# A change to a kernel

A Trainium2 kernel in raw Bass. Each change is traced through the code before it is run; then its result is given, and at the end why.

## The inputs

From the reference program:

~~~python
kernel_name = 'mk_adaln_d1_jaxref_r8_9ac680'
_drawn_inputs = setup_inputs
def setup_inputs(seed: int=0):
    np.random.seed(seed)
    _w = jnp.asarray
    def _L0_attn_setup():
        import jax, jax.numpy as jnp
        import numpy as np
        B, S, D = (1, 512, 128)
        H, W = (16, 64)
        HD = D // H
        key = jax.random.key(seed)
        k1, k2, k3 = jax.random.split(key, 3)
        x = jax.random.normal(k1, (B, S, D), dtype=jnp.float32)
        w_qkv = jax.random.normal(k2, (D, 3 * D), dtype=jnp.float32) * 0.02
        w_out = jax.random.normal(k3, (D, D), dtype=jnp.float32) * 0.02
        return {'x': x, 'w_qkv': w_qkv, 'w_out': w_out}
    _L0_attn_in = _L0_attn_setup()
    def _L0_ffn_setup():
        import jax, jax.numpy as jnp
        import numpy as np
        DIM = 128
        HID = 352
        E = 8
        TOPK = 2
        B, S = (4, 128)
        key = jax.random.key(seed)
        k_x, k_g, k1, k2, k3 = jax.random.split(key, 5)
        scale_d = 1.0 / np.sqrt(DIM)
        scale_h = 1.0 / np.sqrt(HID)
        return {'x': jax.random.normal(k_x, (B, S, DIM), dtype=jnp.float32), 'Wg': jax.random.normal(k_g, (E, DIM), dtype=jnp.float32) * scale_d, 'W1': jax.random.normal(k1, (E, HID, DIM), dtype=jnp.float32) * scale_d, 'W3': jax.random.normal(k3, (E, HID, DIM), dtype=jnp.float32) * scale_d, 'W2': jax.random.normal(k2, (E, DIM, HID), dtype=jnp.float32) * scale_h}
    _L0_ffn_in = _L0_ffn_setup()
    _L0_c = _w((lambda *s: np.random.randn(*s).astype(np.float32) * 0.05)(8, 128))
    _L0_wmod = _w((lambda *s: np.random.randn(*s).astype(np.float32) * 0.05)(128, 6 * 128) * 128 ** (-0.5))
    _d = {'L0_attn_x': _L0_attn_in['x'], 'L0_attn_w_qkv': _L0_attn_in['w_qkv'], 'L0_attn_w_out': _L0_attn_in['w_out'], 'L0_ffn_Wg': _L0_ffn_in['Wg'], 'L0_ffn_W1': _L0_ffn_in['W1'], 'L0_ffn_W3': _L0_ffn_in['W3'], 'L0_ffn_W2': _L0_ffn_in['W2'], 'L0_c': _L0_c, 'L0_wmod': _L0_wmod}
    _x0 = _d['L0_attn_x']
    _d['L0_attn_x'] = jax.random.normal(jax.random.fold_in(jax.random.key(seed), 1), (8, 256, 128), dtype=_x0.dtype)
    del _x0
    return _d
def setup_inputs(seed=0):
    import zlib
    import numpy as np
    out = dict(_drawn_inputs(seed))
    spreads = {}
    factors = {'L0_attn_w_qkv': 8.0, 'L0_attn_w_out': 8.0}
    for name, (base, spread) in spreads.items():
        noise = np.random.default_rng([zlib.crc32(name.encode()), seed]).standard_normal(out[name].shape)
        drawn = base * np.exp(spread * noise) if base else spread * noise
        out[name] = jnp.asarray(drawn.astype(out[name].dtype))
    for name, factor in factors.items():
        out[name] = (out[name] * factor).astype(out[name].dtype)
    return out
~~~

## The kernel

This version passes the check below. Parts that the changes do not touch are left out, as marked.

~~~python
from contextlib import ExitStack
import concourse.bass as bass
from concourse import mybir
F32 = mybir.dt.float32
BF16 = mybir.dt.bfloat16
I32 = mybir.dt.int32
U32 = mybir.dt.uint32
ALU = mybir.AluOpType
ACT = mybir.ActivationFunctionType
AX_X = mybir.AxisListType.X
P = 128
B, S, D = 8, 256, 128
H, W = 16, 64
# ... lines 14 to 16 left out
NT = B * S // P
TOKENS = B * S
# ... lines 19 to 22 left out
N_EARLY = (COUNTED * TOPK * S - E * (P - 1)) // P
N_LATE = N_SLOTS - N_EARLY
PARTS = B
PART = NT // PARTS
# ... lines 27 to 31 left out
LANE = 40
WIN = W + S
# ... lines 34 to 46 left out
N_CF = _columns(CF, [("ident", P), ("headmask", H), ("iota8", E), ("base8", E), ("tokid", 2 * NT),
                     ("padrow", PAY), ("half", NT)])
N_CR = _columns(CR, [("steps", E * NT), ("tri8", E * E), ("slot", N_LATE * E), ("region", E), ("fours", N_LATE // 4)])
N_CB = _columns(CB, [("ident", P), ("before", P), ("ones", P), ("region", E), ("late", 4 * W), ("none", 4 * W)])
CB_USED = CB["late"][0] + W
def build(nc, x, c_t, wqkv, wout, wmod, wg_t, we, cf, cr, cb, out):
# ... lines 53 to 55 left out
    with ExitStack() as ctx:
        def sb(name, shape, dt=F32):
            return ctx.enter_context(nc.sbuf_tensor(name, shape, dt))
        def sem(name):
            return ctx.enter_context(nc.semaphore(name))
        pairs = [ctx.enter_context(nc.psum_tensor(f"pair{i}", [P, 1024], F32)) for i in range(4)]
        bank = [pairs[i // 2][:, (i % 2) * 512:(i % 2) * 512 + 512] for i in range(8)]
        X, Y, Z = pairs[0], pairs[1], pairs[2]
        Z0, Z1, M0, M1 = bank[4], bank[5], bank[6], bank[7]
# ... lines 65 to 68 left out
        cf_sb = sb("cf_sb", [P, N_CF])
# ... lines 70 to 72 left out
        wqkv_sb = sb("wqkv_sb", [P, 3 * D])
        wout_sb = sb("wout_sb", [P, D])
        wmod_sb = sb("wmod_sb", [P, 6 * D])
# ... lines 76 to 80 left out
        mod_t = sb("mod_t", [P, 2 * B])
        mod_s = sb("mod_s", [B, 4 * D])
        mod_a = sb("mod_a", [B, 2, D])
        mod_b = sb("mod_b", [B, 2, D])
        mod_bc = sb("mod_bc", [P, B * 4 * D])
        quadmask = sb("quadmask", [P, 4])
        perm_o = sb("perm_o", [P, RCOLS])
        x_all = sb("x_all", [P, NT, D])
        stats = sb("stats", [P, NT, 6])
        mv = sb("mv", [P, NT * 2])
        veps = sb("veps", [P, NT])
        rstd = sb("rstd", [P, NT])
        normed = sb("normed", [P, 2, D])
        h_t = sb("h_t", [P, WIN])
        q_sb = sb("q_sb", [P, S])
        qm = [sb(f"qm{i}", [P, 4, S]) for i in range(2)]
        km = [sb(f"km{i}", [P, 4, WIN]) for i in range(2)]
        k_sb = [sb(f"k_sb{i}", [P, WIN]) for i in range(2)]
        v_lane = [sb(f"v_lane{i}", [P, 4 * H, LANE]) for i in range(2)]
# ... lines 100 to 117 left out
        top_v = sb("top_v", [P, NT, TOPK])
# ... lines 119 to 126 left out
        cmp_e = sb("cmp_e", [1, E, NT])
# ... lines 128 to 148 left out
        fin_y = sb("fin_y", [P, NT, TOPK, D])
        fin_b = sb("fin_b", [P, NT, D])
        ex = sb("ex", [P, NT])
        exd = sb("exd", [P, NT])
        w_hi = sb("w_hi", [P, NT])
        w_lo = sb("w_lo", [P, NT])
        def cf_(name, rows=P):
            a, z = CF[name]
            return cf_sb[0:rows, a:z]
# ... lines 158 to 163 left out
        ident, ident_b, headmask = cf_("ident"), cb_("ident"), cf_("headmask")
        ones_b = cb_("ones")
        late = cb_sb[:, CB["late"][0]:CB["late"][0] + W]
        nd_high = nd[:, :, :, :].rearrange("p s j i -> p (s j i)").bitcast(BF16).rearrange(
            "p (s j i h) -> p s j i h", s=4, j=4, h=2)
        def group(t, j):
            return t[32 * j:32 * j + 32]
        def half(t, i):
            return t[64 * i:64 * i + 64]
        def mod(b, which):
            return mod_bc[:, (b * 4 + which) * D:(b * 4 + which + 1) * D]
        def x_tile(t):
# ... lines 176 to 181 stand in the diff
        ld_o = sem("ld_o")
        ld_x = sem("ld_x")
        ld_e = sem("ld_e")
        mod_out = sem("mod_out")
        mod_in = sem("mod_in")
        silu_done = sem("silu_done")
        idle_ready = sem("idle_ready")
# ... lines 189 to 194 stand in the diff
        quad_ready = sem("quad_ready")
        perm_ready = sem("perm_ready")
        s_done = sem("s_done")
        max_x = sem("max_x")
        max_y = sem("max_y")
        rest_ready = sem("rest_ready")
        nd_ready = sem("nd_ready")
        t_done = sem("t_done")
# ... lines 203 to 208 left out
        var_ready = sem("var_ready")
        rstd_ready = sem("rstd_ready")
        normed_ready = sem("normed_ready")
        nt_done = sem("nt_done")
        ht_ready = sem("ht_ready")
        qk_done = sem("qk_done")
        q_copied = sem("q_copied")
        k_copied = sem("k_copied")
# ... lines 217 to 222 stand in the diff
        sums_inverted = sem("sums_inverted")
        on_ready = sem("on_ready")
        ont_done = sem("ont_done")
        ont_copied = sem("ont_copied")
        woutg_ready = sem("woutg_ready")
        y_done = sem("y_done")
        x2_ready = sem("x2_ready")
        stats2_ready = sem("stats2_ready")
# ... lines 231 to 249 left out
        dve_link = sem("dve_link")
# ... lines 251 to 282 left out
        def finish_part(eng, i):
            part = slice(PART * i, PART * i + PART)
            gb = mod(i, 3).unsqueeze(1).to_broadcast([P, PART, D])
            eng.tensor_tensor(fin_b[:, part, :], fin_b[:, part, :], gb, ALU.mult).then_inc(gated_part[i], 1)
            eng.wait_ge(gated_part[i], 1)
            eng.tensor_tensor(fin_b[:, part, :], fin_b[:, part, :], x_all[:, part, :], ALU.add).then_inc(part_done[i], 1)
# ... lines 289 to 292 left out
        WARM = (8, 5)
# ... lines 294 to 305 left out
                step(s, s % 4, [c for c, d in STAGES if s + d >= 0], lambda at: aside(s + 2, at))
            with eng.Fori(1, n) as k:
                for r in range(4):
                    step(k * 4 + (LOOPED + r), (LOOPED + r) % 4, [c for c, _ in STAGES], lambda at: None)
            for r in range(4):
                step(n * 4 + (LOOPED + r), (LOOPED + r) % 4, [c for c, d in STAGES if d < 3 - r], lambda at: None)
        def after(s, n):
            return not isinstance(s, int) or s >= n
# ... lines 314 to 327 stand in the diff
            sp.dma_start(wg_sb[:, :], wg_t).then_inc(ld_o, 16)
            sp.dma_start(cr_sb[:, :], cr).then_inc(ld_o, 16)
            sp.wait_ge(mod_done, 1)
            sp.dma_start(mod_rows, mod_s[:, :]).then_inc(mod_out, 16)
            sp.wait_ge(mod_out, 16)
            sp.dma_start(mod_bc[:, :], mod_rows.rearrange("b n -> (b n)").partition_broadcast(P)).then_inc(mod_in, 16)
            sp.dma_start(we_sb[:, :], we).then_inc(ld_e, 16)
            def load(s, r):
                if after(s, 4):
                    sp.wait_ge(xt_done, s - 3)
                    sp.wait_ge(ix_ready, s - 3)
                row = sp.value_load(table[0:1, bass.ds(s, 1)], min_val=0, max_val=N_ROWS - P)
                sp.dma_start(xt_in[r][:, :], routed[bass.ds(row, P), :]).then_inc(xt_loaded[r], 16)
            sp.wait_ge(table_ready, 1)
            for r in range(2):
                sp.wait_ge(scattered[r], 16 + 64 * ((COUNTED + 1 - r) // 2))
            for s in range(N_EARLY):
                load(s, s % 4)
            sp.wait_ge(table_ready, 2)
            sp_pads = [e for e in range(E) if e not in ACT_PADS]
            for e in sp_pads:
                pad(sp, e, padded[0])
            sp.wait_ge(padded[0], 16 * len(sp_pads))
            sp.wait_ge(padded[1], 16 * len(ACT_PADS))
            for r in scattered:
                sp.wait_ge(r, 16 + 64 * (B // 2))
            n_fours = late_fours(sp)
            with sp.Fori(N_EARLY // 4, n_fours + N_EARLY // 4) as k:
                for r in range(4):
                    load(k * 4 + r, r)
            for r in range(4):
                sp.wait_ge(y_out[r], n_fours * 16 + 4 * N_EARLY)
            rv = ranked.rearrange("(t p k) d -> p t (k d)", k=TOPK, p=P)
            for i in range(PARTS):
                part = slice(PART * i, PART * (i + 1))
                sp.dma_start(fin_y[:, part, :, :].rearrange("p t k d -> p t (k d)"),
                             rv[:, part, :]).then_inc(fin_in[i], 16)
            ov = out.rearrange("b (a p) d -> p (b a) d", p=P)
            for i in range(PARTS):
                part = slice(PART * i, PART * (i + 1))
                sp.wait_ge(part_done[i], 1)
                sp.dma_start(ov[:, part, :], fin_b[:, part, :]).then_inc(fin_out, 16)
            sp.wait_ge(fin_out, 16 * PARTS)
        @block.tensor
        def _(pe):
            mm = pe.matmul
# ... lines 374 to 383 stand in the diff
                mm(M0[:, S:2 * S], wqkv_sb[:, D:2 * D], h_t[:, W:WIN], start=True, stop=True).then_inc(qk_done, 1)
            def project_v():
                for c in range(4):
                    last = mm(M1[:, c * P:(c + 1) * P], h_t[:, c * W:c * W + 2 * W], wqkv_sb[:, 2 * D:3 * D],
                              start=True, stop=True)
                last.then_inc(v_done, 1)
            def scores(g):
                b, pair = g // 2, g % 2
                par = b % 2
                if g >= 2:
                    pe.wait_ge(exp_x, g - 1)
                if g >= 1:
                    pe.wait_ge(max_y, g)
                for n in range(2):
                    for a in range(2):
                        for i in range(2):
                            sv = S_BANKS[2 * i + n].rearrange("p (s k) -> p s k", s=4)
# ... lines 401 to 411 stand in the diff
                        last = mm(half(S_BANKS[j], a), group(q_sb, j)[:, c * W:c * W + W],
                                  group(km[par], j)[:, :, c * W:c * W + 2 * W], start=False, stop=True,
                                  skip_group_check=True)
                last.then_inc(s_done, 1)
            def neg_max_t(g):
                pe.wait_ge(nd_ready, g + 1)
                for quad in range(4):
                    last = mm(M1[:, quad * P:quad * P + P], nd_high[:, quad, :, :, 1].rearrange("p j i -> p (j i)"), ident_b, start=True, stop=True)
                last.then_inc(t_done, 1)
            def scores_t(g):
                b, pair = g // 2, g % 2
# ... lines 423 to 430 left out
                if pair == 0 and b >= 2:
                    pe.wait_ge(h2t_copied, b - 1)
                if pair == 1 and b >= 1:
                    pe.wait_ge(ont_copied, b)
                if pair == 0:
                    pe.wait_ge(qm_ready, b + 1)
                for j in range(4):
                    mm(F_BANKS[j], group(ones_b, j), group(negt, j), start=True, stop=False, skip_group_check=True)
                for a in range(2):
                    c = 2 * pair + a
                    for j in range(4):
                        fv = F_BANKS[j].rearrange("p (s q) -> p s q", s=4)
                        mm(fv[:, :, a * W:(a + 1) * W], group(k_sb[par], j)[:, c * W:c * W + 2 * W],
                           group(qm[par], j)[:, :, c * W:(c + 1) * W], start=False, stop=False, skip_group_check=True)
                for n in range(2):
                    for i in range(2):
                        fv = F_BANKS[2 * i + n].rearrange("p (s q) -> p s q", s=8)
                        one = half(ident_b, i)[:, 64 * i:64 * i + 64].unsqueeze(1).to_broadcast([W, 8, W])
                        last = mm(half(fv, 1), half(late, i), one, start=False, stop=True, skip_group_check=True)
                last.then_inc(f_done, 1)
            def pv(g):
                b, pair = g // 2, g % 2
# ... lines 453 to 455 left out
                for quad in range(4):
                    for a in range(2):
                        c = 2 * pair + a
                        at = (quad // 2) * P + a * W
                        low = HD * (1 - quad % 2)
                        for j in range(4):
                            last = mm(group(Z0, j)[:, at:at + W], v_lane[par][:, c * H + 4 * j + quad, low:low + 32],
                                      pt[:, j, quad * P + a * W:quad * P + a * W + W], start=(quad == 0 and a == 0),
                                      stop=(quad % 2 == 1), skip_group_check=True)
                last.then_inc(pv_done, 1)
            def output_t(e):
# ... lines 467 to 469 left out
                for p in range(2):
                    for r in range(2):
                        at = (2 * p + r) * RCOLS
                        last = mm(M0[:, at:at + RCOLS], o_sb[:, p, r, :], perm_o[:, :], start=True, stop=True,
                                  skip_group_check=True)
                last.then_inc(rt_done, 1)
            def on_transpose(e, m):
                pe.wait_ge(on_ready, e + 1)
                for p in range(2):
                    last = pe.transpose(m[:, p * P:(p + 1) * P], o_n[:, p, :], ident)
                last.then_inc(ont_done, 1)
            def out_project(e, m):
                pe.wait_ge(ont_copied, e + 1)
                pe.wait_ge(woutg_ready, e + 1)
                for p in range(2):
                    last = mm(m[:, p * D:(p + 1) * D], on_t[:, p, :], wout_g[:, :], start=True, stop=True,
                              skip_group_check=True)
                last.then_inc(y_done, 1)
            def h2_transpose(e, m):
                pe.wait_ge(h2_ready, e + 1)
                for p in range(2):
                    last = pe.transpose(m[:, p * P:(p + 1) * P], pay[e % 2][:, p, 0, 0:D], ident)
                last.then_inc(h2t_done, 1)
            GATE_AT, PREFIX_AT = 4 * RCOLS, 2 * P
            def gate(e, m):
                pe.wait_ge(h2t_copied, e + 1)
                for p in range(2):
                    at = GATE_AT + p * E
                    last = mm(m[:, at:at + E], h2_t[:, p, :], wg_sb[:, :], start=True, stop=True,
                              skip_group_check=True)
                last.then_inc(gate_done, 1)
            def prefix(e, m):
                pe.wait_ge(hot_ready, e + 1)
                for p in range(2):
                    at = m[:, PREFIX_AT + p * E:PREFIX_AT + (p + 1) * E]
                    mm(at, cb_("before"), hot_b[:, p, :], start=True, stop=False, skip_group_check=True)
                    if p:
                        mm(at, ones_b, hot_b[:, 0, :], start=False, stop=False, skip_group_check=True)
                    last = mm(at, ones_b, hot_sum[:, :], start=False, stop=True, skip_group_check=True)
                last.then_inc(prefix_done, 1)
# ... lines 510 to 521 stand in the diff
                if b + 1 < B:
                    pe.wait_ge(negt_ready, 2 * b + 1)
                    project_v()
                if b < B:
                    scores_t(2 * b)
                if b == B - 1:
                    pe.wait_ge(rows_ready, COUNTED)
                    count(M1)
                if b + 1 < B:
                    pe.wait_ge(k_copied, b + 2)
                if b >= 2:
                    pe.wait_ge(x2_ready, b - 1)
                    gate(b - 2, M0)
# ... lines 535 to 542 left out
            def period1(b):
                if b + 1 < B:
                    scores(2 * b + 2)
                if b >= 1:
                    pe.wait_ge(exp_z, 2 * b + 1)
                    on_transpose(b - 1, Z1)
                pv(2 * b)
                if b >= 2:
                    pe.wait_ge(sc8_ready, b - 1)
                    prefix(b - 2, M0)
                if b >= 1:
                    out_project(b - 1, M0)
                scores_t(2 * b + 1)
                if b >= 1:
                    pe.wait_ge(x2_ready, b)
# ... lines 558 to 564 stand in the diff
            warm_up(WARM[0])
            pe.wait_ge(ld_c, 32)
# ... lines 567 to 587 stand in the diff
                period1(b)
            period0(B)
            pe.wait_ge(ld_e, 16)
            pe.wait_ge(table_ready, 1)
            w_at = [pe.alloc_register(f"w_at{q}") for q in range(4)]
            def weights(q, at, n):
                w = pe.snap(w_at[q], min_val=0, max_val=(E - 1) * WE)
                return we_sb[:, bass.ds(w + at, n)]
            def step(s, r, stages, aside):
                if "h" in stages:
                    n = (r + 1) % 2
                    pe.wait_ge(xt_copied, s + 2)
                    mm(H1_BANK[n][:, 0:HID], x_t[n][:, :], weights((r + 1) % 4, 0, HID), start=True,
                       stop=True).then_inc(h1_done, 1)
                    mm(H3_BANK[n][:, 0:HID], x_t[n][:, :], weights((r + 1) % 4, HID, HID), start=True,
                       stop=True).then_inc(h3_done, 1)
                if "x" in stages:
# ... lines 605 to 610 left out
                    pe.transpose(XT_BANK[:, 0:P], xt_in[q][:, 0:D], ident).then_inc(xt_done, 1)
                if "t" in stages:
                    pe.wait_ge(gated_ready, s + 1)
                    for k in range(KT):
                        last = pe.transpose(GT_BANK[r % 2][:, k * P:(k + 1) * P],
                                            gated[r % 2][:, k * P:(k + 1) * P], ident)
                    last.then_inc(gt_done, 1)
                if "y" in stages:
# ... lines 619 to 622 left out
                    for k in range(KT):
                        last = mm(Y_BANK[:, 0:D], gated_t[n][:, k * P:(k + 1) * P],
# ... lines 625 to 661 left out
                        count_all(XT_BANK)
            def count_all(m):
                at = m[:, 0:E]
                mm(at, ones_b, hot_sum[:, :], start=True, stop=False, skip_group_check=True)
                mm(at, ones_b, hot_2[:, :], start=False, stop=True, skip_group_check=True).then_inc(count_done, 1)
            over_slots(pe, step, aside)
        @block.scalar
        def _(act):
# ... lines 670 to 691 stand in the diff
                src, done = (X, exp_x) if half == 0 else (Z, exp_z)
                act.wait_ge(f_done, g + 1)
                act.activation(pt[:, 2 * half:2 * half + 2, :].rearrange("p j k -> p (j k)"), src[:, :],
                               ACT.Exp).then_inc(done, 1)
            def copy_neg_max(g):
                act.wait_ge(t_done, g + 1)
                act.copy(negt[:, :], M1).then_inc(negt_ready, 1)
            def copy_output(g):
# ... lines 700 to 702 left out
                act.copy(o_sb[:, g % 2, :, :].rearrange("p r q -> p (r q)"), Z0[:, 0:2 * P]).then_inc(o_copied, 1)
# ... lines 704 to 712 left out
            def period0(b):
                if b >= 2:
                    copy_h2t(b - 2, Z1)
# ... lines 716 to 725 left out
            def period1(b):
                if b >= 1:
                    copy_on_t(b - 1, Z1)
                copy_output(2 * b)
                if b >= 2:
                    copy_pay(b - 2)
                exp_to(2 * b + 1, 0)
                if b + 1 < B:
# ... lines 734 to 748 stand in the diff
                period1(b)
            period0(B)
            def step(s, r, stages, aside):
                if "h" in stages:
                    n = (r + 1) % 2
                    act.wait_ge(h1_done, s + 2)
                    if after(s, 1):
                        act.wait_ge(gated_ready, s)
# ... lines 757 to 792 left out
        def _(dve):
            links = [0]
            def link(ins):
                links[0] += 1
                ins.then_inc(dve_link, 1)
                dve.wait_ge(dve_link, links[0])
            dve.memset(idle[:, :], 0.0).then_inc(idle_ready, 1)
            dve.memset(h_t[:, 0:W], 0.0)
# ... lines 801 to 803 left out
            last.then_inc(zeroed, 1)
            def norm_stats(t, n):
                for i in range(t, t + n):
                    last = dve.bn_stats(stats[:, i, :], x_all[:, i, :])
                link(last)
                for i in range(t, t + n):
                    last = dve.bn_aggr(mv[:, 2 * i:2 * i + 2], stats[:, i, :])
                link(last)
                dve.tensor_scalar(veps[:, t:t + n], mv[:, :].rearrange("p (t k) -> p t k", k=2)[:, t:t + n, 1],
                                  EPS, None, ALU.add).then_inc(var_ready, 1)
            def norm(b, group_n):
                dve.wait_ge(rstd_ready, group_n)
                if b >= 1:
                    dve.wait_ge(nt_done, b)
                for p in range(2):
                    t = b * 2 + p
                    last = dve.tensor_scalar(normed[:, p, :], x_tile(t), mv[:, 2 * t:2 * t + 1],
                                             rstd[:, t:t + 1], ALU.subtract, ALU.mult)
                last.then_inc(normed_ready, 1)
            def neg_max(g):
                dve.wait_ge(s_done, g + 1)
                if g >= 1:
                    dve.wait_ge(t_done, g)
                for half, (src, done) in enumerate(((X, max_x), (Y, max_y))):
                    dve.tensor_reduce(nd[:, :, 2 * half:2 * half + 2, 0].rearrange("p s j -> p j s"),
                                      src[:, :].rearrange("p (j s k) -> p j s k", j=2, s=4), AX_X, ALU.max,
                                      negate=True).then_inc(done, 1)
                dve.wait_ge(max_y, g + 1)
                dve.tensor_tensor(nd[:, :, :, 1], nd[:, :, :, 0], nd_high[:, :, :, 0, 1],
                                  ALU.subtract).then_inc(rest_ready, 1)
                dve.wait_ge(rest_ready, g + 1)
                dve.tensor_tensor(nd[:, :, :, 2], nd[:, :, :, 1], nd_high[:, :, :, 1, 1],
                                  ALU.subtract).then_inc(nd_ready, 1)
            def divide_output(e):
                dve.wait_ge(rt_done, e + 1)
                rv = M0[:, 0:4 * RCOLS].rearrange("p (x c) -> p x c", c=RCOLS)
                dve.reciprocal(rden[:, :, :], rv[:, :, 64:RCOLS]).then_inc(sums_inverted, 1)
                dve.wait_ge(sums_inverted, e + 1)
                dve.tensor_tensor(o_n[:, :, :].rearrange("p a (r g d) -> p (a r) g d", r=2, g=8),
                                  rv[:, :, 0:64].rearrange("p x (g d) -> p x g d", g=8),
                                  rden[:, :, :].unsqueeze(3).to_broadcast([P, 4, 8, HD]),
                                  ALU.mult).then_inc(on_ready, 1)
            def add_residual(e, m):
                dve.wait_ge(y_done, e + 1)
                x2 = x_all[:, 2 * e:2 * e + 2, :]
# ... lines 849 to 862 left out
            def centre_2(e):
                for p in range(2):
                    last = dve.scalar_tensor_tensor(out=centred[:, p, :], in0=x_tile(e * 2 + p), scalar=mv2[:, p, 0:1],
                                                    in1=mod(e, 1), op0=ALU.subtract, op1=ALU.mult)
                last.then_inc(centred_ready, 1)
            def modulate_2(e):
# ... lines 869 to 874 left out
                for p in range(2):
                    last = dve.scalar_tensor_tensor(out=pay[par][:, p, 0, 0:D], in0=centred[:, p, :],
                                                    scalar=rstd2[:, p:p + 1], in1=mod(e, 2), op0=ALU.mult,
# ... lines 878 to 880 left out
            def choose_experts(e, m):
# ... lines 882 to 894 left out
                dve.tensor_tensor(hot[:, :, :, :], ix8[:, :, 0:TOPK].unsqueeze(3).to_broadcast([P, 2, TOPK, E]),
                                  cf_("iota8").unsqueeze(1).unsqueeze(1).to_broadcast([P, 2, TOPK, E]),
# ... lines 897 to 901 left out
            def place_rows(e, m):
                dve.wait_ge(prefix_done, e + 1)
                dve.tensor_tensor(junk[:, :, :, :], hot[:, :, :, :],
                                  m[:, PREFIX_AT:PREFIX_AT + 2 * E].rearrange("p (a e) -> p a e", a=2).unsqueeze(2)
                                  .to_broadcast([P, 2, TOPK, E]), ALU.mult).then_inc(junk_ready, 1)
# ... lines 907 to 916 left out
            def table_tiles(early):
                dve.wait_ge(count_read, 1 if early else 2)
                link(dve.scalar_tensor_tensor(out=n_e[:, :], in0=ends[:, :], scalar=float(P - 1) if early else 0.0,
# ... lines 920 to 922 left out
                link(dve.tensor_tensor(cmp_e[:, :, :], n_e[:, :].unsqueeze(2).to_broadcast([1, E, NT]),
                                       cr_("steps").rearrange("p (e j) -> p e j", e=E), ALU.is_gt))
                link(dve.tensor_reduce(tiles_e[:, :], cmp_e[:, :, :], AX_X, ALU.add))
                if not early:
                    link(dve.tensor_tensor(tiles_e[:, :], tiles_e[:, :], used[:, 0:E], ALU.subtract))
            def table_sums(early):
                link(dve.tensor_tensor(cum_m[:, :, :], cr_("tri8").rearrange("p (e f) -> p e f", e=E),
                                       tiles_e[:, :].unsqueeze(1).to_broadcast([1, E, E]), ALU.mult))
                dve.tensor_tensor(jump[:, :], cr_("region") if early else hop[:, :], tiles_e[:, :], ALU.subtract)
                link(dve.tensor_reduce(cum_e[:, :], cum_m[:, :, :], AX_X, ALU.add))
            def table_passed(n):
                slots = cr_("slot").rearrange("p (s e) -> p s e", e=E)[:, 0:n, :]
                link(dve.tensor_tensor(ge[:, 0:n, :], slots, cum_e[:, :].unsqueeze(1).to_broadcast([1, n, E]), ALU.is_ge))
                dve.tensor_reduce(slot_e[:, 0:n], ge[:, 0:n, :], AX_X, ALU.add)
                link(dve.tensor_tensor(ge_t[:, 0:n, :], ge[:, 0:n, :], jump[:, :].unsqueeze(1).to_broadcast([1, n, E]),
                                       ALU.mult))
            def table_rows(n, first):
                link(dve.tensor_reduce(slot_t[:, 0:n], ge_t[:, 0:n, :], AX_X, ALU.add))
                dve.tensor_scalar(slot_e[:, 0:n], slot_e[:, 0:n], float(E - 1), None, ALU.min)
                slots = cr_("slot").rearrange("p (s e) -> p s e", e=E)[:, 0:n, 0]
                link(dve.scalar_tensor_tensor(out=slot_t[:, 0:n], in0=slot_t[:, 0:n], scalar=used[:, 0:1], in1=slots,
                                              op0=ALU.add, op1=ALU.add))
                dve.tensor_scalar(table[:, N_SLOTS + first:N_SLOTS + first + n], slot_e[:, 0:n], float(WE), None, ALU.mult)
                dve.tensor_scalar(table[:, first:first + n], slot_t[:, 0:n], float(E * REGION // P), float(P),
                                  ALU.min, ALU.mult).then_inc(table_ready, 1)
            def table_used():
                link(dve.tensor_scalar(taken[:, 1:], cum_e[:, :], float(N_EARLY), None, ALU.min))
# ... lines 950 to 957 stand in the diff
            dve.tensor_scalar(mod_t[:, 0:B], Z0[:, 0:B], 1.0, None, ALU.add)
            dve.tensor_copy(mod_t[:, B:2 * B], Z0[:, B:2 * B]).then_inc(mod_t_ready, 1)
            norm(0, 1)
            dve.wait_ge(mod_mm, 1)
            gates = Z1[0:B, :].rearrange("b (k d) -> b k d", k=4)[:, 0:4:3, :]
# ... lines 963 to 988 stand in the diff
                if b == B - 1:
                    read_counts(M1, 1)
                if b >= 1:
                    divide_output(b - 1)
                if b >= 2:
                    choose_experts(b - 2, M0)
                if b == 0:
                    norm_stats(4, 4)
# ... lines 997 to 1003 stand in the diff
                if b == 0:
                    norm_stats(8, 4)
                    dve.wait_ge(mod_in, 16)
                if b == B - 1:
                    table_tiles(True)
                    table_sums(True)
                    table_passed(N_EARLY)
                    table_rows(N_EARLY, 0)
                if b >= 1:
                    add_residual(b - 1, M0)
                if b >= 2:
                    place_rows(b - 2, M0)
# ... lines 1016 to 1030 left out
            def rank_weights():
                dve.wait_ge(ex_ready, 2)
                link(dve.tensor_scalar(exd[:, :], ex[:, :], 1.0, None, ALU.add))
                link(dve.reciprocal(w_hi[:, :], exd[:, :]))
                dve.tensor_tensor(w_lo[:, :], ex[:, :], w_hi[:, :], ALU.mult).then_inc(w_ready, 1)
            def aside(i, at):
# ... lines 1037 to 1064 left out
                if i == 10:
                    if at == "a":
                        table_passed(N_LATE)
                    if at == "c":
                        table_rows(N_LATE, N_EARLY)
                        link(dve.tensor_scalar(begun[:, :], cr_("fours"), cum_e[:, E - 1:E], None, ALU.is_lt))
# ... lines 1071 to 1075 left out
            def step(s, r, stages, aside):
                aside("a")
                if "h" in stages:
# ... lines 1079 to 1083 left out
                    dve.tensor_tensor(gated[n][:, 0:HID], H3_BANK[n][:, 0:HID], act1[n][:, :],
                                      ALU.mult).then_inc(gated_ready, 1)
# ... lines 1086 to 1100 left out
            for i in range(PARTS):
                dve.wait_ge(weighted, i + 1)
                for t in range(PART * i, PART * (i + 1)):
                    last = dve.scalar_tensor_tensor(out=fin_b[:, t, :], in0=fin_y[:, t, 0, :], scalar=w_hi[:, t:t + 1],
                                                    in1=fin_b[:, t, :], op0=ALU.mult, op1=ALU.add)
                last.then_inc(summed, 1)
                if i not in POOL_PARTS:
                    dve.wait_ge(summed, i + 1)
                    finish_part(dve, i)
# ... lines 1110 to 1124 stand in the diff
            def inv_std2(e):
                pool.wait_ge(var2_ready, e + 1)
                pool.tensor_tensor(rstd2[:, :], veps2[:, :], cf_("half")[:, 0:2], ALU.pow).then_inc(rstd2_ready, 1)
            def gate_wout(b):
                if b >= 1:
                    pool.wait_ge(y_done, b)
                pool.tensor_tensor(wout_g[:, :], wout_sb[:, :], mod(b, 0), ALU.mult).then_inc(woutg_ready, 1)
            def mask_q(b):
                pool.wait_ge(q_copied, b + 1)
                if b >= 2:
                    pool.wait_ge(f_done, 2 * b - 2)
# ... lines 1136 to 1147 stand in the diff
                pool.wait_ge(pay_ready, e + 1)
            def scatter_tile(e, p):
# ... lines 1150 to 1183 stand in the diff
                    rows_chosen(b - 2)
                    scatter_tile(b - 2, 0)
                gate_wout(b)
            pool.wait_ge(pv_done, G)
            scatter_tile(B - 3, 1)
# ... lines 1189 to 1195 stand in the diff
                                        y_sb[q][:, :], None, bounds_check=TOPK * TOKENS - 1,
                                        oob_is_err=False).then_inc(y_out[q], 16)
            store(0, 0)
            rows_chosen(B - 2)
            scatter_tile(B - 2, 0)
            store(1, 1)
            scatter_tile(B - 2, 1)
            for s in range(2, 6):
# ... lines 1204 to 1216 left out
def constants():
# ... lines 1218 to 1221 left out
    put("ident", np.eye(P))
# ... lines 1223 to 1225 left out
    put("tokid", (np.arange(2 * NT) // 2 * P + row) * TOPK + np.arange(2 * NT) % 2)
# ... lines 1227 to 1230 left out
    put("steps", np.tile(np.arange(NT) * P, E))
# ... lines 1232 to 1237 left out
    put("ident", np.eye(P))
# ... lines 1239 to 1241 left out
    late = np.where(np.arange(W) > row % W, MASKED, 0.0)
    put("late", np.repeat(late[:, None], 4, 1))
    put("none", np.full((P, 4 * W), MASKED))
    return f, v, g.astype(mybir.dt.np(BF16))
def kernel(L0_attn_x, L0_attn_w_qkv, L0_attn_w_out, L0_ffn_Wg, L0_ffn_W1, L0_ffn_W3, L0_ffn_W2, L0_c, L0_wmod):
# ... lines 1247 to 1256 left out
    arrays = {
        "x": a(L0_attn_x), "c_t": a(np.asarray(L0_c).T), "wqkv": a(L0_attn_w_qkv), "wout": a(L0_attn_w_out),
        "wmod": a(L0_wmod), "wg_t": a(np.asarray(L0_ffn_Wg).T), "we": a(we), "cf": f, "cr": v, "cb": g,
# ... lines 1260 to 1263 left out
    out = nc.dram_tensor("out", [B, S, D], F32, kind="ExternalOutput").ap()
# ... lines 1265 to 1267 left out
~~~

## The check

Each version is built for the chip and then run in the instruction-level simulator with its race detector on. The run must end, and the outputs must be finite and agree with the reference within bounds. A version can fail by a data race, a semaphore race, a deadlock, NaN or inf, wrong values, a read of memory that it has not written, or a refusal by the build. The simulator fills memory that was never written with NaN and refuses most reads of bytes that still belong to an earlier tile.

## Change 1, to the kernel above

~~~diff
--- before.py
+++ after.py
@@ -176,6 +176,7 @@
             return x_all[:, t, :]
         ld_c = sem("ld_c")
         ld_x0 = sem("ld_x0")
+        ld_f = sem("ld_f")
         ld_w = sem("ld_w")
         ld_m = sem("ld_m")
         ld_b = sem("ld_b")
@@ -189,6 +190,7 @@
         mod_t_mm = sem("mod_t_mm")
         mod_t_ready = sem("mod_t_ready")
         mod_mm = sem("mod_mm")
+        mod_read = sem("mod_read")
         mod_done = sem("mod_done")
         zeroed = sem("zeroed")
         lanes_zeroed = sem("lanes_zeroed")
@@ -217,6 +219,7 @@
         qm_ready = sem("qm_ready")
         km_pool = sem("km_pool")
         km_dve = sem("km_dve")
+        kz_done = sem("kz_done")
         v_done = sem("v_done")
         v_copied = sem("v_copied")
         rt_done = sem("rt_done")
@@ -314,14 +317,14 @@
         @block.sync
         def _(sp):
             xv = x.rearrange("b (a p) d -> p (b a) d", p=P)
-            sp.dma_start(x_all[:, 0:2, :], xv[:, 0:2, :]).then_inc(ld_x0, 16)
+            sp.dma_start(x_all[:, 0:4, :], xv[:, 0:4, :]).then_inc(ld_x0, 16)
             sp.dma_start(ct_sb[:, :], c_t).then_inc(ld_c, 16)
             sp.dma_start(wmod_sb[:, 0:2 * D], wmod[:, 0:2 * D]).then_inc(ld_c, 16)
-            sp.dma_start(cf_sb[:, :], cf).then_inc(ld_x0, 16)
+            sp.dma_start(cf_sb[:, :], cf).then_inc(ld_f, 16)
+            sp.dma_start(wmod_sb[:, 2 * D:6 * D], wmod[:, 2 * D:6 * D]).then_inc(ld_m, 16)
             sp.dma_start(wqkv_sb[:, :], wqkv).then_inc(ld_w, 16)
-            sp.dma_start(wmod_sb[:, 2 * D:6 * D], wmod[:, 2 * D:6 * D]).then_inc(ld_m, 16)
             sp.dma_start(cb_sb[:, :], cb[:, 0:CB_USED]).then_inc(ld_b, 16)
-            sp.dma_start(x_all[:, 2:NT, :], xv[:, 2:NT, :]).then_inc(ld_x, 16)
+            sp.dma_start(x_all[:, 4:NT, :], xv[:, 4:NT, :]).then_inc(ld_x, 16)
             wv = wout.rearrange("(j r e) n -> r j e n", j=4, r=2)
             for r in range(2):
                 sp.dma_start(wout_sb[64 * r:64 * r + 64, :], wv[r]).then_inc(ld_o, 16)
@@ -374,10 +377,10 @@
             def warm_up(n):
                 for _ in range(n):
                     mm(bank[2], idle[:, 0:P], idle[:, :], start=True, stop=True)
-            def norm_t(b):
+            def norm_t(b, m):
                 pe.wait_ge(normed_ready, b + 1)
-                pe.transpose(M0[:, 0:P], normed[:, 0, :], ident)
-                pe.transpose(M0[:, P:2 * P], normed[:, 1, :], ident).then_inc(nt_done, 1)
+                pe.transpose(m[:, 0:P], normed[:, 0, :], ident)
+                pe.transpose(m[:, P:2 * P], normed[:, 1, :], ident).then_inc(nt_done, 1)
             def project_qk(b):
                 pe.wait_ge(ht_ready, b + 1)
                 mm(M0[:, 0:S], wqkv_sb[:, 0:D], h_t[:, W:WIN], start=True, stop=True)
@@ -401,11 +404,12 @@
                             mm(half(sv, a)[:, :, W:2 * W], half(ident_b, i)[:, 64 * i:64 * i + 64],
                                half(late, i).unsqueeze(1).to_broadcast([W, 4, W]), start=True, stop=False,
                                skip_group_check=True)
-                if pair == 0:
+                if g == 0:
+                    pe.wait_ge(q_copied, 1)
+                    pe.wait_ge(km_dve, 1)
+                elif pair == 0:
                     pe.wait_ge(k_copied, b + 1)
-                    pe.wait_ge(km_pool, b + 1)
-                    if b == 0:
-                        pe.wait_ge(km_dve, 1)
+                    pe.wait_ge(km_pool, b)
                 for a in range(2):
                     c = 2 * pair + a
                     for j in range(4):
@@ -510,12 +514,12 @@
             def count(m):
                 mm(m[:, 0:E], ones_b, hot_sum[:, :], start=True, stop=True).then_inc(count_done, 1)
             def period0(b):
-                if b < B:
+                if 1 <= b < B:
                     scores(2 * b + 1)
                 if b >= 2:
                     pe.wait_ge(exp_z, 2 * b)
                     h2_transpose(b - 2, Z1)
-                if b + 1 < B:
+                if 1 <= b < B - 1:
                     project_qk(b + 1)
                 if b >= 1:
                     pv(2 * b - 1)
@@ -558,7 +562,7 @@
                 if b >= 2:
                     pe.wait_ge(junk_ready, b - 1)
                 if b + 2 < B:
-                    norm_t(b + 2)
+                    norm_t(b + 2, M0)
                 if b + 1 < B:
                     neg_max_t(2 * b + 2)
             pe.wait_ge(idle_ready, 1)
@@ -567,21 +571,26 @@
             pe.wait_ge(silu_done, 1)
             mm(Z0[:, 0:B], wmod_sb[:, D:2 * D], silu_c[:, :], start=True, stop=True)
             mm(Z0[:, B:2 * B], wmod_sb[:, 0:D], silu_c[:, :], start=True, stop=True).then_inc(mod_t_mm, 1)
-            warm_up(WARM[1])
-            pe.wait_ge(ld_x0, 32)
-            norm_t(0)
             pe.wait_ge(ld_m, 16)
             mm(Z1[0:B, :], silu_c[:, :], wmod_sb[:, 2 * D:6 * D], start=True, stop=True).then_inc(mod_mm, 1)
+            pe.wait_ge(ld_f, 16)
+            norm_t(0, M0)
+            warm_up(WARM[1])
             pe.wait_ge(ld_w, 16)
+            pe.wait_ge(ht_ready, 1)
+            pe.wait_ge(mod_t_ready, 1)
+            mm(Z0[:, 0:S], wqkv_sb[:, D:2 * D], h_t[:, W:WIN], start=True, stop=True).then_inc(kz_done, 1)
             project_qk(0)
             project_v()
+            pe.wait_ge(mod_read, 1)
+            norm_t(1, Z1)
             pe.wait_ge(ld_b, 16)
             scores(0)
-            norm_t(1)
+            pe.wait_ge(k_copied, 1)
+            project_qk(1)
+            scores(1)
             pe.wait_ge(v_copied, 1)
             neg_max_t(0)
-            pe.wait_ge(mod_t_ready, 1)
-            pe.wait_ge(mod_done, 1)
             pe.wait_ge(ld_o, 64)
             for b in range(B):
                 period0(b)
@@ -670,22 +679,25 @@
             act.wait_ge(ld_c, 32)
             act.activation(silu_c[:, :], ct_sb[:, :], ACT.Silu).then_inc(silu_done, 1)
             act.activation(warm[:, :], ct_sb[:, 0:1], ACT.Exp)
-            def modulate(b):
+            def modulate(b, m):
                 act.wait_ge(nt_done, b + 1)
                 if b >= 1:
                     act.wait_ge(v_done, b)
-                act.activation(h_t[:, W:WIN], M0[:, 0:S], ACT.Identity, bias=mod_t[:, B + b:B + b + 1],
+                act.activation(h_t[:, W:WIN], m[:, 0:S], ACT.Identity, bias=mod_t[:, B + b:B + b + 1],
                                scale=mod_t[:, b:b + 1]).then_inc(ht_ready, 1)
             def copy_qk(b):
                 k_to = k_sb[b % 2]
                 act.wait_ge(qk_done, b + 1)
                 if b >= 1:
                     act.wait_ge(qm_ready, b)
+                    act.wait_ge(s_done, 2 * b)
                 act.activation(q_sb[:, :], M0[:, 0:S], ACT.Copy, scale=float(HD) ** -0.5).then_inc(q_copied, 1)
                 act.copy(k_to[:, 0:W], M0[:, S:S + 1].to_broadcast([P, W]))
                 act.copy(k_to[:, W:WIN], M0[:, S:2 * S]).then_inc(k_copied, 1)
             def copy_v(b):
                 act.wait_ge(v_done, b + 1)
+                if b < 2:
+                    act.wait_ge(lanes_zeroed, 3 * b + 3)
                 act.copy(v_lane[b % 2][:, :, HD:2 * HD],
                          M1.rearrange("p (h e) -> p h e", e=HD)).then_inc(v_copied, 1)
             def exp_to(g, half):
@@ -734,15 +746,14 @@
                     copy_neg_max(2 * b + 2)
                 exp_to(2 * b + 1, 1)
                 if b + 2 < B:
-                    modulate(b + 2)
+                    modulate(b + 2, M0)
             act.wait_ge(mod_t_ready, 1)
             act.wait_ge(zeroed, 1)
-            act.wait_ge(lanes_zeroed, 6)
-            act.wait_ge(ld_x0, 32)
-            modulate(0)
+            act.wait_ge(ld_f, 16)
+            modulate(0, M0)
             copy_qk(0)
             copy_v(0)
-            modulate(1)
+            modulate(1, Z1)
             copy_neg_max(0)
             for b in range(B):
                 period0(b)
@@ -950,8 +961,9 @@
                 link(dve.tensor_tensor(used[:, 0:E], taken[:, 1:], taken[:, 0:E], ALU.subtract))
                 link(dve.tensor_tensor(hop[:, :], used[:, 1:], used[:, 0:E], ALU.subtract))
                 link(dve.tensor_tensor(hop[:, :], hop[:, :], cr_("region"), ALU.add))
-            dve.wait_ge(ld_x0, 32)
-            norm_stats(0, 2)
+            dve.wait_ge(ld_x0, 16)
+            norm_stats(0, 4)
+            dve.wait_ge(ld_f, 16)
             dve.tensor_reduce(quadmask[:, :], headmask.rearrange("p (j s) -> p s j", s=4), AX_X,
                               ALU.add).then_inc(quad_ready, 1)
             dve.wait_ge(mod_t_mm, 1)
@@ -963,26 +975,28 @@
             mod_g = mod_s[:, :].rearrange("b (k d) -> b k d", k=4)[:, 0:4:3, :]
             dve.tensor_scalar(mod_s[:, D:2 * D], Z1[0:B, 2 * D:3 * D], 1.0, None, ALU.add)
             link(dve.tensor_scalar(mod_a[:, :, :], gates, -1.0, None, ALU.mult))
+            norm(1, 1)
             dve.tensor_copy(mod_s[:, 2 * D:3 * D], Z1[0:B, D:2 * D])
-            link(dve.tensor_tensor(mod_b[:, :, :], mod_a[:, :, :], gates, ALU.max))
+            dve.tensor_tensor(mod_b[:, :, :], mod_a[:, :, :], gates, ALU.max).then_inc(mod_read, 1)
+            dve.wait_ge(quad_ready, 1)
+            dve.wait_ge(kz_done, 1)
+            dve.tensor_tensor(km[0][:, :, 0:W], Z0[:, 0:1].unsqueeze(1).to_broadcast([P, 4, W]),
+                              quadmask[:, :].unsqueeze(2).to_broadcast([P, 4, W]), ALU.mult)
+            dve.tensor_tensor(km[0][:, :, W:WIN], Z0[:, 0:S].unsqueeze(1).to_broadcast([P, 4, S]),
+                              quadmask[:, :].unsqueeze(2).to_broadcast([P, 4, S]), ALU.mult).then_inc(km_dve, 1)
+            dve.wait_ge(zeroed, 1)
+            neg_max(0)
+            dve.wait_ge(mod_read, 1)
             link(dve.tensor_scalar(mod_b[:, :, :], mod_b[:, :, :], 0.25, None, ALU.max))
             link(dve.tensor_scalar(mod_a[:, :, :], gates, 0.0, 2.0, ALU.is_ge, ALU.mult))
             dve.scalar_tensor_tensor(out=mod_g, in0=mod_a[:, :, :], scalar=-1.0, in1=mod_b[:, :, :], op0=ALU.add,
                                      op1=ALU.mult).then_inc(mod_done, 1)
-            dve.wait_ge(quad_ready, 1)
-            dve.wait_ge(k_copied, 1)
-            dve.tensor_tensor(km[0][:, 2:4, :], k_sb[0][:, :].unsqueeze(1).to_broadcast([P, 2, WIN]),
-                              quadmask[:, 2:4].unsqueeze(2).to_broadcast([P, 2, WIN]), ALU.mult).then_inc(km_dve, 1)
-            dve.wait_ge(ld_x, 16)
-            norm_stats(2, 2)
-            norm(1, 2)
-            dve.wait_ge(zeroed, 1)
-            neg_max(0)
             dve.wait_ge(ld_b, 16)
             dve.tensor_copy(hot_sum[:, :], cb_("region"))
             dve.memset(taken[:, 0:1], 0.0)
             dve.memset(used[:, :], 0.0)
             dve.wait_ge(ld_o, 64)
+            dve.wait_ge(ld_x, 16)
             def period0(b):
                 if b < B:
                     neg_max(2 * b + 1)
@@ -997,7 +1011,7 @@
                 if b == 1:
                     norm_stats(12, 4)
                 if b + 2 < B:
-                    norm(b + 2, 3 if b < 2 else 4 if b < 4 else 5)
+                    norm(b + 2, 2 if b < 2 else 3 if b < 4 else 4)
             def period1(b):
                 if b + 1 < B:
                     neg_max(2 * b + 2)
@@ -1110,15 +1124,13 @@
         @block.gpsimd
         def _(pool):
             slots = counter(pool, "slots")
-            for v in v_lane:
+            def zero_lanes(i):
+                v = v_lane[i]
                 pool.memset(v[:, :, :].rearrange("p h e -> p (h e)"), 0.0).then_inc(lanes_zeroed, 1)
-            pool.wait_ge(lanes_zeroed, 2)
-            for v in v_lane:
+                pool.wait_ge(lanes_zeroed, 3 * i + 1)
                 pool.memset(v[:, :, 3 * HD:4 * HD], 1.0).then_inc(lanes_zeroed, 1)
-            pool.wait_ge(lanes_zeroed, 4)
-            for v in v_lane:
+                pool.wait_ge(lanes_zeroed, 3 * i + 2)
                 pool.memset(v[0:W, 0:H, 3 * HD:4 * HD], 0.0).then_inc(lanes_zeroed, 1)
-            pool.wait_ge(lanes_zeroed, 6)
             def inv_std(count, t, n):
                 pool.wait_ge(var_ready, count)
                 pool.tensor_tensor(rstd[:, t:t + n], veps[:, t:t + n], cf_("half")[:, 0:n], ALU.pow).then_inc(rstd_ready, 1)
@@ -1136,12 +1148,12 @@
                 pool.tensor_tensor(qm[b % 2][:, :, :], q_sb[:, :].unsqueeze(1).to_broadcast([P, 4, S]),
                                    quadmask[:, :].unsqueeze(2).to_broadcast([P, 4, S]),
                                    ALU.mult).then_inc(qm_ready, 1)
-            def mask_k(b, quads):
+            def mask_k(b):
                 pool.wait_ge(k_copied, b + 1)
                 if b >= 2:
                     pool.wait_ge(s_done, 2 * b - 2)
-                pool.tensor_tensor(km[b % 2][:, 0:quads, :], k_sb[b % 2][:, :].unsqueeze(1).to_broadcast([P, quads, WIN]),
-                                   quadmask[:, 0:quads].unsqueeze(2).to_broadcast([P, quads, WIN]),
+                pool.tensor_tensor(km[b % 2][:, :, :], k_sb[b % 2][:, :].unsqueeze(1).to_broadcast([P, 4, WIN]),
+                                   quadmask[:, :].unsqueeze(2).to_broadcast([P, 4, WIN]),
                                    ALU.mult).then_inc(km_pool, 1)
             def rows_chosen(e):
                 pool.wait_ge(rows_ready, e + 1)
@@ -1150,34 +1162,34 @@
                 for k in range(TOPK):
                     at = bass.IndirectOffsetOnAxis(ap=row_u[e % 2][:, 2 * p + k:2 * p + k + 1], axis=0)
                     pool.indirect_dma_start(routed[:, :], at, pay[e % 2][:, p, k, :], None).then_inc(scattered[e % 2], 16)
-            pool.wait_ge(ld_x0, 32)
-            inv_std(1, 0, 2)
+            zero_lanes(0)
+            pool.wait_ge(ld_f, 16)
+            inv_std(1, 0, 4)
+            zero_lanes(1)
             block4 = ident.rearrange("p (j k d) -> p j k d", j=4, k=4)
             pool.tensor_copy(perm_o[:, 0:64].rearrange("p (j k d) -> p j k d", j=4, k=2), block4[:, :, 0:2, :])
             pool.tensor_copy(perm_o[:, 64:RCOLS].rearrange("p (j k) -> p j k", j=4),
                              block4[:, :, 2:4, 0]).then_inc(perm_ready, 1)
             pool.wait_ge(quad_ready, 1)
-            mask_k(0, 2)
             mask_q(0)
-            inv_std(2, 2, 2)
             pool.wait_ge(ld_o, 64)
             for p in range(2):
                 pool.dma_start(routed[E * REGION + p * W:E * REGION + (p + 1) * W, :],
                                cf_("padrow", W)).then_inc(scattered[p], 16)
-            inv_std(3, 4, 4)
             for b in range(B):
                 if b + 1 < B:
-                    mask_k(b + 1, 4)
+                    mask_k(b + 1)
                 if b >= 3:
                     pool.wait_ge(pv_done, 2 * b)
                     scatter_tile(b - 3, 1)
                 if b + 1 < B:
                     mask_q(b + 1)
                 if b == 0:
-                    inv_std(4, 8, 4)
+                    inv_std(2, 4, 4)
+                    inv_std(3, 8, 4)
                     pool.wait_ge(mod_in, 16)
                 if b == 1:
-                    inv_std(5, 12, 4)
+                    inv_std(4, 12, 4)
                 if b >= 1:
                     inv_std2(b - 1)
                 if b >= 2:
@@ -1189,7 +1201,7 @@
             inv_std2(B - 1)
             def store(s, q):
                 pool.reg_add(slots, slots, 1)
-                pool.wait_ge(ld_x0, 32)
+                pool.wait_ge(ld_f, 16)
                 pool.wait_ge(ye_copied, slots)
                 pool.wait_ge(ix_ready, slots)
                 pool.indirect_dma_start(ranked[:, :], bass.IndirectOffsetOnAxis(ap=ix_u[q][:, 0:1], axis=0),
~~~

### Trace

1. The hunks, in diff order.
- Semaphores `ld_f`, `mod_read` and `kz_done` are added.
- SP: `x_all[:, 0:4]` rides `ld_x0`, `cf_sb` rides `ld_f`, the tail of `wmod` moves ahead of `wqkv`, and `x_all[:, 4:NT]` rides `ld_x`.
- PE: `norm_t(b, m)` takes a bank. `scores` has new waits for g == 0 and `km_pool, b`. `period0` skips `scores` and `project_qk` at b = 0, and `period1` passes M0.
- PE prologue: K is also projected into Z0, `norm_t(1, Z1)` is new, `project_qk(1)` and `scores(1)` are hoisted, and the `mod_done` wait goes.
- ACT: `modulate(b, m)`, an `s_done` wait in `copy_qk`, split `lanes_zeroed` waits, and `modulate(1, Z1)`.
- DVE: `norm_stats(0, 4)`, an early `norm(1, 1)`, `mod_read`, all of `km[0]` from Z0, `neg_max(0)` earlier, the last gate operations later, and new `rstd` counts.
- Pool: `zero_lanes(i)`, whole `mask_k`, renumbered `inv_std`, and `ld_f` in place of `ld_x0`.

2. Loads. Does any printed wait expect 32 on `ld_x0`? It now receives 16, and DVE waits 16. PE, ACT, Pool and `store` use `ld_f` at 16, which has one DMA. The first reader of `x_all[:, 2:4]` is `norm_stats(0, 4)`, behind `ld_x0`. Tiles 4 onward are read in `norm_stats(4, 4)` after `dve.wait_ge(ld_x, 16)`. The identity and `headmask` are read after `ld_f`. This closes.

3. Statistics counts. `var_ready` rises once each for tiles 0–3, 4–7, 8–11 and 12–15. Pool answers with `inv_std(1, 0, 4)` to `inv_std(4, 12, 4)`. `norm(2, 2)` reads tiles 4 and 5, `norm(3, 2)` tiles 6 and 7, `norm(4, 3)` tiles 8 and 9, and `norm(7, 4)` tiles 14 and 15, so the numbers match. At b = 0 Pool reaches `inv_std(2, 4, 4)` behind `mask_k(1)` and `mask_q(1)`. Those need `copy_qk(1)`, which needs `qk_done` 2, `qm_ready` 1 and `s_done` 2, all from prologue work. No cycle appears.

4. Z0. `mm(Z0[:, 0:S], ...)` overwrites what DVE copied into `mod_t`. The line before it is `pe.wait_ge(mod_t_ready, 1)`, carried by the second of the two reads on DVE's strict FIFO. `h_t` is covered by `ht_ready` 1. DVE reads Z0 after `kz_done` 1 and fills columns 0:W and W:WIN of all four quads. Each operation has one tensor from PSUM and one from SBUF, which is legal. `km_dve` gates `scores(0)`. Closed.

5. M0 and M1. `project_qk(0)` overwrites M0 after `ht_ready` 1, the end of ACT's read in `modulate(0, M0)`. `project_qk(1)` follows `k_copied` 1, whose instruction is last among the copies out of M0. `neg_max_t(0)` overwrites M1 after `v_copied` 1. `project_v` in `period0(0)` waits `negt_ready` 1. Closed.

6. `scores(1)`, hoisted: g = 1 waits `max_y` 1, incremented by the Y reduction in `neg_max(0)`, after the X reduction on the same engine. Then `copy_qk(1)` waits `s_done` 2 before replacing `q_sb`, while `mask_q(0)` is covered by `qm_ready` 1. `km_pool` now counts from batch 1: `scores(2)` wants 1 and `scores(14)` wants 7, and `mask_k(b + 1)` supplies exactly seven. Closed.

7. Lanes: `zero_lanes(0)` leaves the count at 3 and `zero_lanes(1)` at 6. `copy_v(0)` waits 3 and `copy_v(1)` waits 6. The inner waits are 1, 2 and 4, 5. Closed.

8. Z1 is the new home of `norm_t(1, Z1)`. Before it PE has `pe.wait_ge(mod_read, 1)`. Is the operation that raises `mod_read` DVE's last read of the modulation rows in Z1? `gates = Z1[0:B, :]...[:, 0:4:3, :]` is a view of Z1, columns 0:128 and 384:512 of partitions 0 to 7. DVE reads it in `mod_a` times -1 and in `mod_b` max, which carries `mod_read`. The sequence then runs through `km[0]`, `neg_max(0)`, and
`link(dve.tensor_scalar(mod_a[:, :, :], gates, 0.0, 2.0, ALU.is_ge, ALU.mult))`.
That is a third read of `gates`, after `mod_read`. No copy of the gates is kept: `mod_a` is their negation until this line overwrites it, but the operand here is `gates`, still the PSUM view.

9. Can that read nevertheless precede the overwrite? On PE the order is `norm_t(1, Z1)` and then `scores(0)`, whose last matmul raises `s_done`. The Trainium skill's TensorE page states that matmuls start and end in program order, so `s_done` 1 means both transposes have landed. On DVE `neg_max(0)` opens with `dve.wait_ge(s_done, g + 1)`, i.e. 1, and stands before the third read. The read is therefore always later than the write. The two are ordered, so this pair is no race, and the bytes read are always the wrong ones.

10. What is read: `norm_t` writes `m[:, 0:P]` and `m[:, P:2 * P]`, so Z1 columns 0:256 on all 128 partitions. Group k = 0 of `gates`, columns 0:128, is replaced by features 0 to 7 of normalised tile 2. Group k = 3, columns 384:512, survives. The bytes are written and finite, so neither NaN nor an unwritten read follows.

11. Effect: `mod_b` holds max(|gate|, 0.25) from the correct values. `mod_g` becomes `(mod_a - 1) * mod_b`, with the sign taken from `normed` instead of the gate. `mod_s` columns 0:128 are `mod(b, 0)`, which `gate_wout` multiplies into `wout`. Unrelated signs disagree in about half the places, each with magnitude at least 0.25. The attention branch is added with flipped sign in about half the channels of every batch, and expert selection downstream shifts too.

12. Other accesses of Z1 near that read. ACT's `modulate(1, Z1)` waits `nt_done` 2 and `v_done` 1. DVE's late read waits only `s_done` 1, which does not wait for `ht_ready` 2. Two reads of one bank and quadrants are thus not ordered, and the PSUM page of the Trainium skill counts read against read as a collision. In time, ACT's read starts once `copy_v(0)` ends, while DVE first has scores and two 1024-wide reductions to pass, so overlap is only possible. For `scores_t(0)`, `exp_to` shows the target banks are X and Z, and X still holds `scores(1)` until `neg_max(1)`, which DVE issues after the late read. The waits at its head are left out, so a race there is not established.

13. Forecast: step 9 is certain on every schedule. The build and the semaphore counts hold, the run should end, and the outputs are finite with wrong attention gate signs. The read-read bank overlap of step 12 ranks second, as possible only. Wrong values is the expected first failure.

Verdict before the run: it gives wrong values (chance of passing: 4 in 100).

### Result

The version failed with a data race.

~~~text
PsumBankConflict: PSUM bank conflict (core 0): DVE READ(pair2) and the earlier Activation READ(pair2) both use PSUM bank 5, partitions 0-31, and nothing orders them: the earlier instruction is Activation instruction #8 and engine DVE is only synchronized with Activation instructions through #4.
Prior Instruction I-3311 : ACT Activation wait:S[v_done]>=1 out=[dt.float32@h_t_set+64:[[320, 128], [1, 256]]] in=[dt.float32@pair2_set+512:[[1024, 128], [1, 256]], dt.float32@mod_t_set+9:[[16, 128], [1, 1]], dt.float32@mod_t_set+1:[[16, 128], [1, 1]], 0] func=ActivationFunctionType.Identity  update:S[ht_ready]++1
Current Instruction I-3922 : DVE TensorScalarPtr wait:S[dve_link]>=4 out=[dt.float32@mod_a_set:[[256, 8], [1, 256]]] in=[dt.float32@pair2_set+512:[[1024, 8], [384, 2], [1, 128]], 0, 2] op0=AluOpType.is_ge reverse0=False op1=AluOpType.mult reverse1=False apply_transpose=False is_tensor_scalar_addr=False is_scalar_tensor_tensor=False is_tensor_tensor_scan=False negate_second_output=False  update:S[dve_link]++1
~~~

## Trying a fix

Step 12 found it: DVE I-3922, the late `gates` comparison, and Activation I-3311 (#8), `modulate(1, Z1)`, both read bank 5 of `pair2`; DVE is synchronized only through #4. The sign must come from `mod_a`, which already holds the negated gates, before overwrite.

~~~diff
--- before.py
+++ after.py
@@ -989,6 +989,6 @@
             dve.wait_ge(mod_read, 1)
             link(dve.tensor_scalar(mod_b[:, :, :], mod_b[:, :, :], 0.25, None, ALU.max))
-            link(dve.tensor_scalar(mod_a[:, :, :], gates, 0.0, 2.0, ALU.is_ge, ALU.mult))
-            dve.scalar_tensor_tensor(out=mod_g, in0=mod_a[:, :, :], scalar=-1.0, in1=mod_b[:, :, :], op0=ALU.add,
+            link(dve.tensor_scalar(mod_a[:, :, :], mod_a[:, :, :], 0.0, -2.0, ALU.is_gt, ALU.mult))
+            dve.scalar_tensor_tensor(out=mod_g, in0=mod_a[:, :, :], scalar=1.0, in1=mod_b[:, :, :], op0=ALU.add,
                                      op1=ALU.mult).then_inc(mod_done, 1)
             dve.wait_ge(ld_b, 16)
~~~

All DVE reads of the modulation rows in Z1 now end by `mod_read`, which PE awaits before `norm_t(1, Z1)`. The factor is 1 for a gate at or above zero and -1 below it, zero included. The in-place write follows the waits on `mod_a`'s writer and reader. No count or allocation changes. The remaining risk is a second fault in the reordered prologue, hidden by the first and resting on left-out waits. Chance of passing: 88 in 100.

The patched version passed the check.

The run confirms that taking the sign from `mod_a` clears the conflict, and that the outputs agree; the patched version was not run on a chip. The patch cures the fault: the third read of `gates` is gone, so DVE has no late read of Z1 left in the prologue that could collide with ACT's read or follow the overwrite. It adds no wait and gives up no part of the change; `norm_t(1, Z1)` stays. The printed code shows no second place to mend.

## Why change 1 failed

The rule comes from the message and from the PSUM page of the Trainium skill: two engines may not use one bank and quadrant without an order between them. In the earlier passing kernel batch 1 went through M0, so ACT did not read Z1 in the printed prologue.

A chip would be harmed too: the late read follows the overwrite, giving wrong signs, and overlapping reads can return wrong data.

The trace in hindsight. Step 12 alone named the exact pair (step 9 is about PE's overwrite); it wrote "Two reads of one bank and quadrants are thus not ordered", then discounted it because "overlap is only possible". Step 13 repeated that and put wrong values first. The trace took the detector to need an overlap in time. The check names a race detector, and this run shows that it reports a pair that nothing orders. The run stops there, before any output is compared.

Steps 8 to 11 are right from the code: the overwrite is ordered before the late read, so wrong gate signs would follow if the run went on (not run).

Step 13's forecast that wrong values would be the first failure was false.

To carry over. When a change moves a write into a PSUM bank whose old contents have a reader, find that reader's last read and check that it comes no later than the one carrying the new semaphore. Treat two engines' unordered accesses to one bank and quadrant, two reads included, as a failure, whatever the likely timing.
